# A change to a kernel

A Trainium2 kernel in Tile for eight cores. Each change is traced through the code before it is run; then its result is given, and at the end why.

## The inputs

From the reference program:

~~~python
kernel_name = 'mk_seq_postln_d1_jaxref_r4_2c2746'
_drawn_inputs = setup_float32
def setup_float32(seed: int=0):
    np.random.seed(seed)
    _w = jnp.asarray
    def _L0_attn_setup():
        import jax, jax.numpy as jnp
        import numpy as np
        D_MODEL = 256
        NUM_HEADS = 16
        HEAD_DIM = D_MODEL // NUM_HEADS
        key = jax.random.key(0)
        ks = jax.random.split(key, 5)
        B, S = (4, 512)
        x = jax.random.normal(ks[0], (B, S, D_MODEL), dtype=jnp.float32)
        scale = 1.0 / np.sqrt(D_MODEL)
        qkv_w = jax.random.normal(ks[1], (3 * D_MODEL, D_MODEL), dtype=jnp.float32) * scale
        qkv_b = jnp.zeros((3 * D_MODEL,), dtype=jnp.float32)
        out_w = jax.random.normal(ks[2], (D_MODEL, D_MODEL), dtype=jnp.float32) * scale
        out_b = jnp.zeros((D_MODEL,), dtype=jnp.float32)
        return {'x': x, 'qkv_w': qkv_w, 'qkv_b': qkv_b, 'out_w': out_w, 'out_b': out_b}
    _L0_attn_in = _L0_attn_setup()
    def _L0_ffn_setup():
        import jax, jax.numpy as jnp
        import numpy as np
        B, S, H = (2, 1024, 256)
        E, K, I = (8, 2, 352)
        key = jax.random.key(0)
        ks = jax.random.split(key, 9)
        sc = 0.02
        return {'hidden_states': jax.random.normal(ks[0], (B, S, H), jnp.float32), 'gate_w': jax.random.normal(ks[1], (E, H), jnp.float32) * sc, 'w_gate': jax.random.normal(ks[2], (E, H, I), jnp.float32) * sc, 'w_up': jax.random.normal(ks[3], (E, H, I), jnp.float32) * sc, 'w_down': jax.random.normal(ks[4], (E, I, H), jnp.float32) * sc, 'sw_gate': jax.random.normal(ks[5], (H, I), jnp.float32) * sc, 'sw_up': jax.random.normal(ks[6], (H, I), jnp.float32) * sc, 'sw_down': jax.random.normal(ks[7], (I, H), jnp.float32) * sc, 'shared_gate_w': jax.random.normal(ks[8], (1, H), jnp.float32) * sc}
    _L0_ffn_in = _L0_ffn_setup()
    _d = {'L0_attn_x': _L0_attn_in['x'], 'L0_attn_qkv_w': _L0_attn_in['qkv_w'], 'L0_attn_qkv_b': _L0_attn_in['qkv_b'], 'L0_attn_out_w': _L0_attn_in['out_w'], 'L0_attn_out_b': _L0_attn_in['out_b'], 'L0_ffn_gate_w': _L0_ffn_in['gate_w'], 'L0_ffn_w_gate': _L0_ffn_in['w_gate'], 'L0_ffn_w_up': _L0_ffn_in['w_up'], 'L0_ffn_w_down': _L0_ffn_in['w_down'], 'L0_ffn_sw_gate': _L0_ffn_in['sw_gate'], 'L0_ffn_sw_up': _L0_ffn_in['sw_up'], 'L0_ffn_sw_down': _L0_ffn_in['sw_down'], 'L0_ffn_shared_gate_w': _L0_ffn_in['shared_gate_w']}
    _x0 = _d['L0_attn_x']
    _d['L0_attn_x'] = jax.random.normal(jax.random.fold_in(jax.random.key(0), 1), (8, 1024, 256), dtype=_x0.dtype)
    del _x0
    return _d
def setup_float32(seed=0):
    import zlib
    import numpy as np
    out = dict(_drawn_inputs(seed))
    spreads = {'L0_attn_qkv_b': (0.0, 0.1), 'L0_attn_out_b': (0.0, 0.1)}
    factors = {'L0_ffn_gate_w': 4.616,
     'L0_ffn_w_gate': 4.053,
     'L0_ffn_w_up': 4.014,
     'L0_ffn_w_down': 4.003,
     'L0_ffn_sw_gate': 5.509,
     'L0_ffn_sw_up': 5.466,
     'L0_ffn_sw_down': 5.456,
     'L0_ffn_shared_gate_w': 8.0}
    for name, (base, spread) in spreads.items():
        noise = np.random.default_rng([zlib.crc32(name.encode()), seed]).standard_normal(out[name].shape)
        drawn = base * np.exp(spread * noise) if base else spread * noise
        out[name] = jnp.asarray(drawn.astype(out[name].dtype))
    for name, factor in factors.items():
        out[name] = (out[name] * factor).astype(out[name].dtype)
    return out
def setup_inputs():
    return {k: jnp.asarray(v).astype(jnp.bfloat16) for k, v in setup_float32(0).items()}
~~~

## The kernel

This version passes the check below.

~~~python
import concourse.bass as bass
import concourse.tile as tile
from concourse import mybir
F32 = mybir.dt.float32
BF16 = mybir.dt.bfloat16
AF = mybir.ActivationFunctionType
ALU = mybir.AluOpType
AX = mybir.AxisListType
S = 1024
D = 256
H = 16
E = 8
I = 352
T = 256
NB = S // T
GAMMA = 0.2
def input_shard_spec():
    return {"L0_attn_x": (("core_a", "core_b", "hbm"), None, None)}
def kernel(tc, ins, outs):
    nc = tc.nc
    x_d = ins["L0_attn_x"]
    out_d = outs[0]
    pools = []
    def pool(**kw):
        p = tc.tile_pool(**kw)
        pools.append(p)
        return p.__enter__()
    const = pool(name="const", bufs=1)
    work = pool(name="work", bufs=2)
    psum = pool(name="psum", bufs=1, space=bass.MemoryType.PSUM)
    x_sb = const.tile([128, 8, D], BF16, name="x_sb")
    qkvw = const.tile([128, 6, D], BF16, name="qkvw")
    wo_sb = const.tile([128, 2, D], BF16, name="wo_sb")
    gw_sb = const.tile([16, D], BF16, name="gw_sb")
    qkvb = const.tile([1, 3 * D], BF16, name="qkvb")
    outb = const.tile([1, D], BF16, name="outb")
    nc.vector.memset(gw_sb[:], 0.0)
    nc.sync.dma_start(out=x_sb[:], in_=x_d[0].rearrange("(n p) d -> p n d", p=128))
    nc.scalar.dma_start(out=qkvw[:], in_=ins["L0_attn_qkv_w"].rearrange("(n p) d -> p n d", p=128))
    nc.sync.dma_start(out=qkvb[:], in_=ins["L0_attn_qkv_b"][:].rearrange("(o d) -> o d", o=1))
    nc.sync.dma_start(out=wo_sb[:], in_=ins["L0_attn_out_w"].rearrange("(n p) d -> p n d", p=128))
    nc.sync.dma_start(out=outb[:], in_=ins["L0_attn_out_b"][:].rearrange("(o d) -> o d", o=1))
    nc.sync.dma_start(out=gw_sb[0:8, :], in_=ins["L0_ffn_gate_w"][:, :])
    nc.sync.dma_start(out=gw_sb[8:9, :], in_=ins["L0_ffn_shared_gate_w"][:, :])
    ident = const.tile([128, 128], BF16, name="ident")
    nc.gpsimd.memset(ident[:], 1.0)
    nc.gpsimd.affine_select(
        out=ident[:], in_=ident[:], compare_op=ALU.is_equal, fill=0.0, base=0,
        pattern=[[-1, 128]], channel_multiplier=1,
    )
    sel = const.tile([128, 128], BF16, name="sel")
    nc.vector.memset(sel[:], 0.0)
    for j in range(4):
        nc.vector.memset(sel[32 * j : 32 * j + 16, 32 * j + 16 : 32 * j + 17], -4.0 * GAMMA)
    ones_row = const.tile([1, 512], BF16, name="ones_row")
    nc.vector.memset(ones_row[:], 1.0)
    neghalf = const.tile([128, 4], F32, name="neghalf")
    nc.gpsimd.memset(neghalf[:], -0.5)
    wqT = const.tile([128, 2, H, 32], BF16, name="wqT")
    wkT = const.tile([128, 2, H, 32], BF16, name="wkT")
    nc.gpsimd.memset(wqT[:], 0.0)
    nc.gpsimd.memset(wkT[:], 0.0)
    qb = const.tile([1, H, 32], BF16, name="qb")
    kb = const.tile([1, H, 32], BF16, name="kb")
    nc.vector.memset(qb[:], 0.0)
    nc.vector.memset(kb[:], 0.0)
    nc.vector.memset(kb[:, :, 16:17], 1.0)
    nc.vector.tensor_copy(qb[:, :, 0:16], qkvb[:, 0:D].rearrange("o (h d) -> o h d", d=16))
    nc.vector.tensor_copy(kb[:, :, 0:16], qkvb[:, D : 2 * D].rearrange("o (h d) -> o h d", d=16))
    v_aug = const.tile([128, 8, H, 32], BF16, name="v_aug")
    nc.gpsimd.memset(v_aug[:, :, :, 16:32], 1.0)
    wg = const.tile([128, 2, 9, I], BF16, name="wg")
    wu = const.tile([128, 2, 9, I], BF16, name="wu")
    wd = const.tile([128, 9, 3, D], BF16, name="wd")
    for e in range(9):
        gsrc = ins["L0_ffn_w_gate"][e] if e < 8 else ins["L0_ffn_sw_gate"][:, :]
        usrc = ins["L0_ffn_w_up"][e] if e < 8 else ins["L0_ffn_sw_up"][:, :]
        dsrc = ins["L0_ffn_w_down"][e] if e < 8 else ins["L0_ffn_sw_down"]
        nc.sync.dma_start(out=wg[:, :, e, :], in_=gsrc.rearrange("(k p) i -> p k i", p=128))
        nc.sync.dma_start(out=wu[:, :, e, :], in_=usrc.rearrange("(k p) i -> p k i", p=128))
        nc.sync.dma_start(out=wd[:, e, 0:2, :], in_=dsrc[0:256, :].rearrange("(c p) h -> p c h", p=128))
        nc.sync.dma_start(out=wd[0:96, e, 2, :], in_=dsrc[256:352, :])
    def ps(tag, shape, dt=F32, bufs=1):
        return psum.tile(shape, dt, name=tag, tag=tag, bufs=bufs)
    xT = const.tile([128, 2, S], BF16, name="xT")
    wvT = const.tile([128, 2, D], BF16, name="wvT")
    for kc in range(2):
        t = ps("sc", [128, S], BF16, 2)
        for n in range(8):
            nc.tensor.transpose(t[:, n * 128 : (n + 1) * 128], x_sb[:, n, kc * 128 : (kc + 1) * 128], ident[:])
        (nc.vector.tensor_copy if kc == 0 else nc.scalar.copy)(xT[:, kc, :], t[:])
    for r, (dst, eng) in enumerate(((wqT, nc.vector.tensor_copy), (wkT, nc.scalar.copy), (None, nc.vector.tensor_copy))):
        t = ps("gu", [128, 2, D], BF16, 2)
        for kc in range(2):
            for n in range(2):
                nc.tensor.transpose(
                    t[:, kc, n * 128 : (n + 1) * 128], qkvw[:, 2 * r + n, kc * 128 : (kc + 1) * 128], ident[:]
                )
        if dst is None:
            eng(wvT[:], t[:])
        else:
            eng(dst[:, :, :, 0:16], t[:].rearrange("p k (h d) -> p k h d", d=16))
    qT = [const.tile([128, S], BF16, name=f"qT{g}") for g in range(4)]
    kT = [const.tile([128, S], BF16, name=f"kT{g}") for g in range(4)]
    def qk_group(g):
        for hf in range(2):
            cs = slice(hf * 512, hf * 512 + 512)
            kp = ps("gu", [128, 512], F32, 2)
            for kc in range(2):
                nc.tensor.matmul(
                    kp[:], wkT[:, kc, 4 * g : 4 * g + 4, :].rearrange("p h d -> p (h d)"), xT[:, kc, cs],
                    start=(kc == 0), stop=False,
                )
            nc.tensor.matmul(
                kp[:], kb[:, 4 * g : 4 * g + 4, :].rearrange("p h d -> p (h d)"), ones_row[:], start=False, stop=True
            )
            (nc.scalar.copy if g == 0 else nc.vector.tensor_copy)(kT[g][:, cs], kp[:])
        for hf in range(2):
            cs = slice(hf * 512, hf * 512 + 512)
            qp = ps("gu", [128, 512], F32, 2)
            for kc in range(2):
                nc.tensor.matmul(
                    qp[:], wqT[:, kc, 4 * g : 4 * g + 4, :].rearrange("p h d -> p (h d)"), xT[:, kc, cs],
                    start=(kc == 0), stop=False, skip_group_check=True,
                )
            nc.tensor.matmul(
                qp[:], qb[:, 4 * g : 4 * g + 4, :].rearrange("p h d -> p (h d)"), ones_row[:],
                start=False, stop=False, skip_group_check=True,
            )
            sq = work.tile([128, 512], BF16, name="sq")
            nc.scalar.activation(sq[:], qp[:], AF.Square)
            nc.tensor.matmul(qp[:], sel[:], sq[:], start=False, stop=True, skip_group_check=True)
            nc.vector.tensor_copy(qT[g][:, cs], qp[:])
    def v_proj():
        for n2 in range(4):
            vp = ps("y", [128, 2, D], F32, 1)
            for i in range(2):
                n = 2 * n2 + i
                for kc in range(2):
                    nc.tensor.matmul(
                        vp[:, i, :], xT[:, kc, n * 128 : (n + 1) * 128], wvT[:, kc, :],
                        start=(kc == 0), stop=False,
                    )
                nc.tensor.matmul(vp[:, i, :], ones_row[:, 0:128], qkvb[:, 2 * D : 3 * D], start=False, stop=True)
            nc.vector.tensor_copy(
                v_aug[:, 2 * n2 : 2 * n2 + 2, :, 0:16], vp[:].rearrange("p n (h d) -> p n h d", d=16)
            )
    woT = const.tile([128, 2, D], BF16, name="woT")
    gwT = const.tile([128, 2, 16], BF16, name="gwT")
    def late_weights():
        t = ps("gu", [128, 2, D], BF16, 2)
        for kc in range(2):
            for n in range(2):
                nc.tensor.transpose(
                    t[:, kc, n * 128 : (n + 1) * 128], wo_sb[:, n, kc * 128 : (kc + 1) * 128], ident[:]
                )
        nc.vector.tensor_copy(woT[:], t[:])
        t2 = ps("gu", [128, 2, 16], BF16, 2)
        for kc in range(2):
            nc.tensor.transpose(t2[:, kc, :], gw_sb[:, kc * 128 : (kc + 1) * 128], ident[0:16, 0:16])
        nc.vector.tensor_copy(gwT[:], t2[:])
    NT = T // 128
    KB = 512 // T
    def attention(b, cu):
        q0 = b * T
        for g in range(4):
            if b == 0 and g > 0:
                qk_group(g)
            pv = ps("pv", [128, T], F32, 1)
            for kk in range(8 // KB):
                pts = []
                for jp in range(2):
                    sc = ps("sc", [128, 2, KB, T], F32, 2)
                    for kb_ in range(KB):
                        k0 = (kk * KB + kb_) * 128
                        for jj in range(2):
                            r0 = 32 * (2 * jp + jj)
                            nc.tensor.matmul(
                                sc[:, jj, kb_, :], kT[g][r0 : r0 + 17, k0 : k0 + 128], qT[g][r0 : r0 + 17, q0 : q0 + T],
                                start=True, stop=True,
                            )
                    pt = work.tile([128, 2, KB, T], BF16, name="pt", bufs=8)
                    nc.scalar.activation(pt[:], sc[:], AF.Exp, scale=0.25)
                    pts.append(pt)
                for kb_ in range(KB):
                    kbi = kk * KB + kb_
                    for j in range(4):
                        nc.tensor.matmul(
                            pv[32 * j : 32 * j + 32, :], v_aug[:, kbi, 4 * g + j, :], pts[j // 2][:, j % 2, kb_, :],
                            start=(kbi == 0), stop=(kbi == 7), tile_position=(0, 32 * j),
                        )
            nc.vector.tensor_copy(cu[:, g, :], pv[:])
    def layernorm_stats(r, name):
        st = work.tile([128, NT, 6], F32, name=name + "st")
        mv = work.tile([128, NT, 2], F32, name=name + "mv")
        for i in range(NT):
            nc.vector.bn_stats(st[:, i, :], r[:, i, :])
            nc.vector.bn_aggr(mv[:, i, :], st[:, i, :])
        ve = work.tile([128, NT], F32, name=name + "ve")
        rs = work.tile([128, NT], F32, name=name + "rs")
        nc.gpsimd.tensor_scalar(ve[:], mv[:, :, 1], 1e-5, None, op0=ALU.add)
        nc.gpsimd.tensor_tensor(rs[:], ve[:], neghalf[:, 0:NT], op=ALU.pow)
        return mv, rs
    def post_attention(b, cu):
        x1 = work.tile([128, NT, D], F32, name="x1")
        r = work.tile([128, NT, D], F32, name="r")
        ctxT = work.tile([128, 2, T], BF16, name="ctxT")
        for i in range(NT):
            tp = ps("gu", [128, 4, 4, 32], BF16, 2)
            for g in range(4):
                nc.tensor.transpose(
                    tp[:, g, :, :].rearrange("p h d -> p (h d)"), cu[:, g, i * 128 : (i + 1) * 128], ident[:]
                )
            rec = work.tile([128, H, 1], F32, name="rec")
            tpv = tp[:].rearrange("p g h d -> p (g h) d")
            nc.vector.reciprocal(rec[:], tpv[:, :, 16:17])
            cn = work.tile([128, H, 16], BF16, name="cn")
            nc.vector.tensor_tensor(cn[:], tpv[:, :, 0:16], rec[:].to_broadcast([128, H, 16]), op=ALU.mult)
            tq = ps("gu", [128, 2, 128], BF16, 2)
            for kc in range(2):
                nc.tensor.transpose(
                    tq[:, kc, :], cn[:, 8 * kc : 8 * kc + 8, :].rearrange("p h d -> p (h d)"), ident[:]
                )
            nc.vector.tensor_copy(ctxT[:, :, i * 128 : (i + 1) * 128], tq[:])
        ap = ps("gu", [128, NT, D], F32, 2)
        for i in range(NT):
            for kc in range(2):
                nc.tensor.matmul(
                    ap[:, i, :], ctxT[:, kc, i * 128 : (i + 1) * 128], woT[:, kc, :], start=(kc == 0), stop=False
                )
            nc.tensor.matmul(ap[:, i, :], ones_row[:, 0:128], outb[:], start=False, stop=True)
        nc.vector.tensor_tensor(r[:], ap[:], x_sb[:, b * NT : (b + 1) * NT, :], op=ALU.add)
        mv, rs = layernorm_stats(r, "a")
        x1h = work.tile([128, NT, D], BF16, name="x1h")
        x1l = work.tile([128, NT, D], BF16, name="x1l")
        for i in range(NT):
            nc.vector.tensor_scalar(
                x1[:, i, :], r[:, i, :], mv[:, i, 0:1], rs[:, i : i + 1], op0=ALU.subtract, op1=ALU.mult
            )
        nc.gpsimd.tensor_copy(x1h[:], x1[:])
        nc.gpsimd.tensor_tensor(x1l[:], x1[:], x1h[:], op=ALU.subtract)
        x1T = work.tile([128, 2, T], BF16, name="x1T")
        x1Tl = work.tile([128, 2, T], BF16, name="x1Tl")
        for src, dst in ((x1h, x1T), (x1l, x1Tl)):
            tp = ps("gu", [128, 2, T], BF16, 2)
            for i in range(NT):
                for kc in range(2):
                    nc.tensor.transpose(
                        tp[:, kc, i * 128 : (i + 1) * 128], src[:, i, kc * 128 : (kc + 1) * 128], ident[:]
                    )
            nc.vector.tensor_copy(dst[:], tp[:])
        lp = ps("gu", [128, NT, 16], F32, 2)
        for i in range(NT):
            k = 0
            for src in (x1T, x1Tl):
                for kc in range(2):
                    nc.tensor.matmul(
                        lp[:, i, :], src[:, kc, i * 128 : (i + 1) * 128], gwT[:, kc, :], start=(k == 0), stop=(k == 3)
                    )
                    k += 1
        lg = work.tile([128, NT, 16], F32, name="lg")
        nc.vector.tensor_copy(lg[:], lp[:])
        m8 = work.tile([128, NT, 8], F32, name="m8")
        for i in range(NT):
            nc.vector.max(m8[:, i, :], lg[:, i, 0:8])
        ex = work.tile([128, NT, 8], F32, name="ex")
        mk = work.tile([128, NT, 8], F32, name="mk")
        nc.vector.tensor_tensor(ex[:], lg[:, :, 0:8], m8[:, :, 0:1].to_broadcast([128, NT, 8]), op=ALU.subtract)
        nc.vector.tensor_tensor(mk[:], lg[:, :, 0:8], m8[:, :, 1:2].to_broadcast([128, NT, 8]), op=ALU.is_ge)
        nc.scalar.activation(ex[:], ex[:], AF.Exp)
        th = work.tile([128, NT, 1], F32, name="th")
        nc.scalar.activation(th[:], lg[:, :, 8:9], AF.Tanh, scale=0.5)
        nc.vector.tensor_tensor(ex[:], ex[:], mk[:], op=ALU.mult)
        sm = work.tile([128, NT, 1], F32, name="sm")
        nc.vector.reduce_sum(sm[:], ex[:], axis=AX.X)
        nc.vector.tensor_scalar(sm[:], sm[:], 2.0, None, op0=ALU.mult)
        nc.vector.reciprocal(sm[:], sm[:])
        cw = work.tile([128, NT, 9], BF16, name="cw")
        nc.vector.tensor_tensor(cw[:, :, 0:8], ex[:], sm[:].to_broadcast([128, NT, 8]), op=ALU.mult)
        nc.vector.tensor_scalar(cw[:, :, 8:9], th[:], 0.25, 0.25, op0=ALU.mult, op1=ALU.add)
        cB = work.tile([128, 9, T], BF16, name="cB")
        per = 512 // T
        for e0 in range(0, 9, per):
            es = list(range(e0, min(9, e0 + per)))
            bp = ps("gu", [128, per, T], F32, 2)
            for k, e in enumerate(es):
                for i in range(NT):
                    nc.tensor.matmul(
                        bp[:, k, i * 128 : (i + 1) * 128], cw[:, i, e : e + 1].to_broadcast([128, 128]), ident[:],
                        start=True, stop=True,
                    )
            nc.vector.tensor_copy(cB[:, e0 : e0 + len(es), :], bp[:, 0 : len(es), :])
        xe = work.tile([128, 9, 2, T], BF16, name="xe")
        for e in range(9):
            nc.gpsimd.tensor_tensor(
                xe[:, e, :, :], x1T[:], cB[:, e : e + 1, :].to_broadcast([128, 2, T]), op=ALU.mult
            )
        return x1, x1T, xe
    def ffn(b, x1, x1T, xe):
        y = ps("y", [128, NT, D], F32, 1)
        first = True
        for e in range(9):
            for c in range(3):
                n = 128 if c < 2 else 96
                gu = ps("gu", [128, 2, T], F32, 2)
                for kc in range(2):
                    nc.tensor.matmul(
                        gu[:n, 0, :], wg[:, kc, e, c * 128 : c * 128 + n], x1T[:, kc, :], start=(kc == 0), stop=(kc == 1)
                    )
                for kc in range(2):
                    nc.tensor.matmul(
                        gu[:n, 1, :], wu[:, kc, e, c * 128 : c * 128 + n], xe[:, e, kc, :],
                        start=(kc == 0), stop=(kc == 1),
                    )
                th = work.tile([128, T], BF16, name="th_", bufs=3)
                a = work.tile([128, T], BF16, name="a_", bufs=3)
                h = work.tile([128, T], BF16, name="h_", bufs=3)
                nc.scalar.activation(th[:n], gu[:n, 0, :], AF.Tanh, scale=0.5)
                nc.vector.scalar_tensor_tensor(a[:n], th[:n], 1.0, gu[:n, 0, :], op0=ALU.add, op1=ALU.mult)
                nc.vector.tensor_tensor(h[:n], a[:n], gu[:n, 1, :], op=ALU.mult)
                last = e == 8 and c == 2
                for i in range(NT):
                    nc.tensor.matmul(
                        y[:, i, :], h[:n, i * 128 : (i + 1) * 128], wd[:n, e, c, :],
                        start=(first and i == 0), stop=last, skip_group_check=True,
                    )
                first = False
        r = work.tile([128, NT, D], F32, name="r2")
        nc.vector.tensor_tensor(r[:], y[:], x1[:], op=ALU.add)
        mv, rs = layernorm_stats(r, "f")
        o = const.tile([128, NT, D], BF16, name=f"o{b}")
        for i in range(NT):
            nc.vector.tensor_scalar(
                o[:, i, :], r[:, i, :], mv[:, i, 0:1], rs[:, i : i + 1], op0=ALU.subtract, op1=ALU.mult
            )
        every = const.tile([128, 8, NT * D], BF16, name=f"every{b}")
        with tc.collective(replica_groups=[list(range(8))], shared_outs=[every[:]], sems=1) as cc:
            (recv,) = cc.sems
            cc.remote_dma_broadcast_einops(
                every[:], o[:].rearrange("p n d -> p (n d)"), remote_sem=recv, repeat="R p f -> S p R f"
            )
            cc.wait_inc(recv, 16, acquire=[every[:]])
        for i in range(NT):
            nc.sync.dma_start(
                out=out_d[:, b * T + i * 128 : b * T + (i + 1) * 128, :].rearrange("r p d -> p r d"),
                in_=every[:].rearrange("p r (n d) -> p r n d", n=NT)[:, :, i, :],
            )
    qk_group(0)
    v_proj()
    for b in range(NB):
        cu = work.tile([128, 4, T], BF16, name="cu")
        attention(b, cu)
        if b == 0:
            late_weights()
        st = post_attention(b, cu)
        ffn(b, *st)
    for p in reversed(pools):
        p.__exit__(None, None, None)
~~~

## The check

Each version is built for the chip and then run in the instruction-level simulator with its race detector on. The run must end, and the outputs must be finite and agree with the reference within bounds. A version can fail by a data race, a semaphore race, a deadlock, NaN or inf, wrong values, a read of memory that it has not written, or a refusal by the build. The simulator fills memory that was never written with NaN and refuses most reads of bytes that still belong to an earlier tile. Tile gives a tile its slot at its first write; tiles of one tag take their slots in the order in which the code first writes them, while other ready work may be reordered; a deadlock over slots is found when the kernel is built.

## Change 1, to the kernel above

~~~diff
--- before.py
+++ after.py
@@ -11,8 +11,7 @@
 H = 16
 E = 8
 I = 352
-T = 256
-NB = S // T
+BLOCKS = [256, 256, 256, 128, 128]
 GAMMA = 0.2
 def input_shard_spec():
     return {"L0_attn_x": (("core_a", "core_b", "hbm"), None, None)}
@@ -80,17 +79,29 @@
         nc.sync.dma_start(out=wu[:, :, e, :], in_=usrc.rearrange("(k p) i -> p k i", p=128))
         nc.sync.dma_start(out=wd[:, e, 0:2, :], in_=dsrc[0:256, :].rearrange("(c p) h -> p c h", p=128))
         nc.sync.dma_start(out=wd[0:96, e, 2, :], in_=dsrc[256:352, :])
+    man = tc.manual_schedule(engines={mybir.EngineType.PE, mybir.EngineType.Activation, mybir.EngineType.DVE})
+    man.__enter__()
+    in_tail = [False]
+    flip = [0]
     def ps(tag, shape, dt=F32, bufs=1):
         return psum.tile(shape, dt, name=tag, tag=tag, bufs=bufs)
+    def ms(shape, dt=F32):
+        if in_tail[0]:
+            flip[0] += 1
+            if flip[0] % 2:
+                return ps("sc", shape, dt, 2)
+        return ps("m", shape, dt, 3)
     xT = const.tile([128, 2, S], BF16, name="xT")
     wvT = const.tile([128, 2, D], BF16, name="wvT")
     for kc in range(2):
         t = ps("sc", [128, S], BF16, 2)
         for n in range(8):
             nc.tensor.transpose(t[:, n * 128 : (n + 1) * 128], x_sb[:, n, kc * 128 : (kc + 1) * 128], ident[:])
-        (nc.vector.tensor_copy if kc == 0 else nc.scalar.copy)(xT[:, kc, :], t[:])
+        for hf in range(2):
+            cs = slice(hf * 512, hf * 512 + 512)
+            (nc.vector.tensor_copy if hf == 0 else nc.scalar.copy)(xT[:, kc, cs], t[:, cs])
     for r, (dst, eng) in enumerate(((wqT, nc.vector.tensor_copy), (wkT, nc.scalar.copy), (None, nc.vector.tensor_copy))):
-        t = ps("gu", [128, 2, D], BF16, 2)
+        t = ps("m", [128, 2, D], BF16, 3)
         for kc in range(2):
             for n in range(2):
                 nc.tensor.transpose(
@@ -102,38 +113,49 @@
             eng(dst[:, :, :, 0:16], t[:].rearrange("p k (h d) -> p k h d", d=16))
     qT = [const.tile([128, S], BF16, name=f"qT{g}") for g in range(4)]
     kT = [const.tile([128, S], BF16, name=f"kT{g}") for g in range(4)]
+    kz = [const.tile([128, S], BF16, name=f"kz{h}") for h in range(H)]
+    for h in range(H):
+        nc.gpsimd.memset(kz[h][:], 0.0)
+    def proj(p, w, b, g, cs, last):
+        for kc in range(2):
+            nc.tensor.matmul(
+                p[:], w[:, kc, 4 * g : 4 * g + 4, :].rearrange("p h d -> p (h d)"), xT[:, kc, cs],
+                start=(kc == 0), stop=False, skip_group_check=True,
+            )
+        nc.tensor.matmul(
+            p[:], b[:, 4 * g : 4 * g + 4, :].rearrange("p h d -> p (h d)"), ones_row[:],
+            start=False, stop=last, skip_group_check=True,
+        )
     def qk_group(g):
-        for hf in range(2):
-            cs = slice(hf * 512, hf * 512 + 512)
-            kp = ps("gu", [128, 512], F32, 2)
-            for kc in range(2):
-                nc.tensor.matmul(
-                    kp[:], wkT[:, kc, 4 * g : 4 * g + 4, :].rearrange("p h d -> p (h d)"), xT[:, kc, cs],
-                    start=(kc == 0), stop=False,
-                )
-            nc.tensor.matmul(
-                kp[:], kb[:, 4 * g : 4 * g + 4, :].rearrange("p h d -> p (h d)"), ones_row[:], start=False, stop=True
-            )
-            (nc.scalar.copy if g == 0 else nc.vector.tensor_copy)(kT[g][:, cs], kp[:])
-        for hf in range(2):
-            cs = slice(hf * 512, hf * 512 + 512)
-            qp = ps("gu", [128, 512], F32, 2)
-            for kc in range(2):
-                nc.tensor.matmul(
-                    qp[:], wqT[:, kc, 4 * g : 4 * g + 4, :].rearrange("p h d -> p (h d)"), xT[:, kc, cs],
-                    start=(kc == 0), stop=False, skip_group_check=True,
-                )
-            nc.tensor.matmul(
-                qp[:], qb[:, 4 * g : 4 * g + 4, :].rearrange("p h d -> p (h d)"), ones_row[:],
-                start=False, stop=False, skip_group_check=True,
-            )
-            sq = work.tile([128, 512], BF16, name="sq")
-            nc.scalar.activation(sq[:], qp[:], AF.Square)
-            nc.tensor.matmul(qp[:], sel[:], sq[:], start=False, stop=True, skip_group_check=True)
-            nc.vector.tensor_copy(qT[g][:, cs], qp[:])
+        cs = [slice(hf * 512, hf * 512 + 512) for hf in range(2)]
+        kp = ps("m", [128, 512], F32, 3)
+        proj(kp, wkT, kb, g, cs[0], True)
+        qp = [None, None]
+        qp[0] = ps("m", [128, 512], F32, 3)
+        proj(qp[0], wqT, qb, g, cs[0], False)
+        yield
+        (nc.scalar.copy if g == 0 else nc.vector.tensor_copy)(kT[g][:, cs[0]], kp[:])
+        sq = work.tile([128, 512], BF16, name="sq")
+        nc.scalar.activation(sq[:], qp[0][:], AF.Square)
+        kp = ps("m", [128, 512], F32, 3)
+        proj(kp, wkT, kb, g, cs[1], True)
+        yield
+        nc.tensor.matmul(qp[0][:], sel[:], sq[:], start=False, stop=True, skip_group_check=True)
+        (nc.scalar.copy if g == 0 else nc.vector.tensor_copy)(kT[g][:, cs[1]], kp[:])
+        for j in range(4):
+            nc.sync.dma_start(out=kz[4 * g + j][32 * j : 32 * j + 32, :], in_=kT[g][32 * j : 32 * j + 32, :])
+        qp[1] = ps("m", [128, 512], F32, 3)
+        proj(qp[1], wqT, qb, g, cs[1], False)
+        nc.vector.tensor_copy(qT[g][:, cs[0]], qp[0][:])
+        yield
+        sq = work.tile([128, 512], BF16, name="sq")
+        nc.scalar.activation(sq[:], qp[1][:], AF.Square)
+        yield
+        nc.tensor.matmul(qp[1][:], sel[:], sq[:], start=False, stop=True, skip_group_check=True)
+        nc.vector.tensor_copy(qT[g][:, cs[1]], qp[1][:])
     def v_proj():
         for n2 in range(4):
-            vp = ps("y", [128, 2, D], F32, 1)
+            vp = ps("m", [128, 2, D], F32, 3)
             for i in range(2):
                 n = 2 * n2 + i
                 for kc in range(2):
@@ -145,52 +167,23 @@
             nc.vector.tensor_copy(
                 v_aug[:, 2 * n2 : 2 * n2 + 2, :, 0:16], vp[:].rearrange("p n (h d) -> p n h d", d=16)
             )
+            yield
     woT = const.tile([128, 2, D], BF16, name="woT")
     gwT = const.tile([128, 2, 16], BF16, name="gwT")
     def late_weights():
-        t = ps("gu", [128, 2, D], BF16, 2)
+        t = ps("m", [128, 2, D], BF16, 3)
         for kc in range(2):
             for n in range(2):
                 nc.tensor.transpose(
                     t[:, kc, n * 128 : (n + 1) * 128], wo_sb[:, n, kc * 128 : (kc + 1) * 128], ident[:]
                 )
         nc.vector.tensor_copy(woT[:], t[:])
-        t2 = ps("gu", [128, 2, 16], BF16, 2)
+        yield
+        t2 = ps("m", [128, 2, 16], BF16, 3)
         for kc in range(2):
             nc.tensor.transpose(t2[:, kc, :], gw_sb[:, kc * 128 : (kc + 1) * 128], ident[0:16, 0:16])
         nc.vector.tensor_copy(gwT[:], t2[:])
-    NT = T // 128
-    KB = 512 // T
-    def attention(b, cu):
-        q0 = b * T
-        for g in range(4):
-            if b == 0 and g > 0:
-                qk_group(g)
-            pv = ps("pv", [128, T], F32, 1)
-            for kk in range(8 // KB):
-                pts = []
-                for jp in range(2):
-                    sc = ps("sc", [128, 2, KB, T], F32, 2)
-                    for kb_ in range(KB):
-                        k0 = (kk * KB + kb_) * 128
-                        for jj in range(2):
-                            r0 = 32 * (2 * jp + jj)
-                            nc.tensor.matmul(
-                                sc[:, jj, kb_, :], kT[g][r0 : r0 + 17, k0 : k0 + 128], qT[g][r0 : r0 + 17, q0 : q0 + T],
-                                start=True, stop=True,
-                            )
-                    pt = work.tile([128, 2, KB, T], BF16, name="pt", bufs=8)
-                    nc.scalar.activation(pt[:], sc[:], AF.Exp, scale=0.25)
-                    pts.append(pt)
-                for kb_ in range(KB):
-                    kbi = kk * KB + kb_
-                    for j in range(4):
-                        nc.tensor.matmul(
-                            pv[32 * j : 32 * j + 32, :], v_aug[:, kbi, 4 * g + j, :], pts[j // 2][:, j % 2, kb_, :],
-                            start=(kbi == 0), stop=(kbi == 7), tile_position=(0, 32 * j),
-                        )
-            nc.vector.tensor_copy(cu[:, g, :], pv[:])
-    def layernorm_stats(r, name):
+    def layernorm_stats(r, NT, name):
         st = work.tile([128, NT, 6], F32, name=name + "st")
         mv = work.tile([128, NT, 2], F32, name=name + "mv")
         for i in range(NT):
@@ -201,55 +194,50 @@
         nc.gpsimd.tensor_scalar(ve[:], mv[:, :, 1], 1e-5, None, op0=ALU.add)
         nc.gpsimd.tensor_tensor(rs[:], ve[:], neghalf[:, 0:NT], op=ALU.pow)
         return mv, rs
-    def post_attention(b, cu):
+    def post_attention(b, q0, T, cn, res):
+        NT = T // 128
         x1 = work.tile([128, NT, D], F32, name="x1")
         r = work.tile([128, NT, D], F32, name="r")
         ctxT = work.tile([128, 2, T], BF16, name="ctxT")
-        for i in range(NT):
-            tp = ps("gu", [128, 4, 4, 32], BF16, 2)
-            for g in range(4):
-                nc.tensor.transpose(
-                    tp[:, g, :, :].rearrange("p h d -> p (h d)"), cu[:, g, i * 128 : (i + 1) * 128], ident[:]
-                )
-            rec = work.tile([128, H, 1], F32, name="rec")
-            tpv = tp[:].rearrange("p g h d -> p (g h) d")
-            nc.vector.reciprocal(rec[:], tpv[:, :, 16:17])
-            cn = work.tile([128, H, 16], BF16, name="cn")
-            nc.vector.tensor_tensor(cn[:], tpv[:, :, 0:16], rec[:].to_broadcast([128, H, 16]), op=ALU.mult)
-            tq = ps("gu", [128, 2, 128], BF16, 2)
+        tq = ms([128, 2, T], BF16)
+        for i in range(NT):
             for kc in range(2):
                 nc.tensor.transpose(
-                    tq[:, kc, :], cn[:, 8 * kc : 8 * kc + 8, :].rearrange("p h d -> p (h d)"), ident[:]
+                    tq[:, kc, i * 128 : (i + 1) * 128], cn[:, i, 8 * kc : 8 * kc + 8, :].rearrange("p h d -> p (h d)"), ident[:]
                 )
-            nc.vector.tensor_copy(ctxT[:, :, i * 128 : (i + 1) * 128], tq[:])
-        ap = ps("gu", [128, NT, D], F32, 2)
+        nc.vector.tensor_copy(ctxT[:], tq[:])
+        yield
+        ap = ms([128, NT, D], F32)
         for i in range(NT):
             for kc in range(2):
                 nc.tensor.matmul(
                     ap[:, i, :], ctxT[:, kc, i * 128 : (i + 1) * 128], woT[:, kc, :], start=(kc == 0), stop=False
                 )
             nc.tensor.matmul(ap[:, i, :], ones_row[:, 0:128], outb[:], start=False, stop=True)
-        nc.vector.tensor_tensor(r[:], ap[:], x_sb[:, b * NT : (b + 1) * NT, :], op=ALU.add)
-        mv, rs = layernorm_stats(r, "a")
+        nc.vector.tensor_tensor(r[:], ap[:], x_sb[:, q0 // 128 : q0 // 128 + NT, :], op=ALU.add)
+        mv, rs = layernorm_stats(r, NT, "a")
+        yield
         x1h = work.tile([128, NT, D], BF16, name="x1h")
         x1l = work.tile([128, NT, D], BF16, name="x1l")
         for i in range(NT):
             nc.vector.tensor_scalar(
                 x1[:, i, :], r[:, i, :], mv[:, i, 0:1], rs[:, i : i + 1], op0=ALU.subtract, op1=ALU.mult
             )
-        nc.gpsimd.tensor_copy(x1h[:], x1[:])
+        nc.vector.tensor_copy(x1h[:], x1[:])
         nc.gpsimd.tensor_tensor(x1l[:], x1[:], x1h[:], op=ALU.subtract)
+        yield
         x1T = work.tile([128, 2, T], BF16, name="x1T")
         x1Tl = work.tile([128, 2, T], BF16, name="x1Tl")
         for src, dst in ((x1h, x1T), (x1l, x1Tl)):
-            tp = ps("gu", [128, 2, T], BF16, 2)
+            tp = ms([128, 2, T], BF16)
             for i in range(NT):
                 for kc in range(2):
                     nc.tensor.transpose(
                         tp[:, kc, i * 128 : (i + 1) * 128], src[:, i, kc * 128 : (kc + 1) * 128], ident[:]
                     )
             nc.vector.tensor_copy(dst[:], tp[:])
-        lp = ps("gu", [128, NT, 16], F32, 2)
+            yield
+        lp = ms([128, NT, 16], F32)
         for i in range(NT):
             k = 0
             for src in (x1T, x1Tl):
@@ -267,9 +255,11 @@
         mk = work.tile([128, NT, 8], F32, name="mk")
         nc.vector.tensor_tensor(ex[:], lg[:, :, 0:8], m8[:, :, 0:1].to_broadcast([128, NT, 8]), op=ALU.subtract)
         nc.vector.tensor_tensor(mk[:], lg[:, :, 0:8], m8[:, :, 1:2].to_broadcast([128, NT, 8]), op=ALU.is_ge)
+        yield
         nc.scalar.activation(ex[:], ex[:], AF.Exp)
         th = work.tile([128, NT, 1], F32, name="th")
         nc.scalar.activation(th[:], lg[:, :, 8:9], AF.Tanh, scale=0.5)
+        yield
         nc.vector.tensor_tensor(ex[:], ex[:], mk[:], op=ALU.mult)
         sm = work.tile([128, NT, 1], F32, name="sm")
         nc.vector.reduce_sum(sm[:], ex[:], axis=AX.X)
@@ -278,62 +268,83 @@
         cw = work.tile([128, NT, 9], BF16, name="cw")
         nc.vector.tensor_tensor(cw[:, :, 0:8], ex[:], sm[:].to_broadcast([128, NT, 8]), op=ALU.mult)
         nc.vector.tensor_scalar(cw[:, :, 8:9], th[:], 0.25, 0.25, op0=ALU.mult, op1=ALU.add)
-        cB = work.tile([128, 9, T], BF16, name="cB")
+        cB = work.tile([128, 9, T], BF16, name="cB", bufs=1)
+        xe = work.tile([128, 9, 2, T], BF16, name="xe")
         per = 512 // T
-        for e0 in range(0, 9, per):
-            es = list(range(e0, min(9, e0 + per)))
-            bp = ps("gu", [128, per, T], F32, 2)
-            for k, e in enumerate(es):
-                for i in range(NT):
-                    nc.tensor.matmul(
-                        bp[:, k, i * 128 : (i + 1) * 128], cw[:, i, e : e + 1].to_broadcast([128, 128]), ident[:],
-                        start=True, stop=True,
-                    )
-            nc.vector.tensor_copy(cB[:, e0 : e0 + len(es), :], bp[:, 0 : len(es), :])
-        xe = work.tile([128, 9, 2, T], BF16, name="xe")
-        for e in range(9):
-            nc.gpsimd.tensor_tensor(
-                xe[:, e, :, :], x1T[:], cB[:, e : e + 1, :].to_broadcast([128, 2, T]), op=ALU.mult
-            )
-        return x1, x1T, xe
-    def ffn(b, x1, x1T, xe):
-        y = ps("y", [128, NT, D], F32, 1)
-        first = True
-        for e in range(9):
-            for c in range(3):
-                n = 128 if c < 2 else 96
-                gu = ps("gu", [128, 2, T], F32, 2)
-                for kc in range(2):
-                    nc.tensor.matmul(
-                        gu[:n, 0, :], wg[:, kc, e, c * 128 : c * 128 + n], x1T[:, kc, :], start=(kc == 0), stop=(kc == 1)
-                    )
-                for kc in range(2):
-                    nc.tensor.matmul(
-                        gu[:n, 1, :], wu[:, kc, e, c * 128 : c * 128 + n], xe[:, e, kc, :],
-                        start=(kc == 0), stop=(kc == 1),
-                    )
+        prev = None
+        for e0 in range(0, 9 + per, per):
+            if e0 < 9:
+                es = list(range(e0, min(9, e0 + per)))
+                bp = ms([128, per, T], F32)
+                for k, e in enumerate(es):
+                    for i in range(NT):
+                        nc.tensor.matmul(
+                            bp[:, k, i * 128 : (i + 1) * 128], cw[:, i, e : e + 1].to_broadcast([128, 128]), ident[:],
+                            start=True, stop=True,
+                        )
+            if prev is not None:
+                pes, pbp = prev
+                nc.vector.tensor_copy(cB[:, pes[0] : pes[0] + len(pes), :], pbp[:, 0 : len(pes), :])
+                for e in pes:
+                    nc.gpsimd.tensor_tensor(
+                        xe[:, e, :, :], x1T[:], cB[:, e : e + 1, :].to_broadcast([128, 2, T]), op=ALU.mult
+                    )
+            prev = (es, bp)
+            yield
+        res.append((x1, x1T, xe))
+    def ffn(b, q0, T, res):
+        NT = T // 128
+        x1, x1T, xe = res[0]
+        y = ms([128, NT, D], F32)
+        units = [(e, c) for e in range(9) for c in range(3)]
+        n = len(units)
+        gus, hs = {}, {}
+        for k in range(n + 2):
+            if 1 <= k <= n:
+                e, c = units[k - 1]
+                m = 128 if c < 2 else 96
+                gu = gus.pop(k - 1)
                 th = work.tile([128, T], BF16, name="th_", bufs=3)
                 a = work.tile([128, T], BF16, name="a_", bufs=3)
                 h = work.tile([128, T], BF16, name="h_", bufs=3)
-                nc.scalar.activation(th[:n], gu[:n, 0, :], AF.Tanh, scale=0.5)
-                nc.vector.scalar_tensor_tensor(a[:n], th[:n], 1.0, gu[:n, 0, :], op0=ALU.add, op1=ALU.mult)
-                nc.vector.tensor_tensor(h[:n], a[:n], gu[:n, 1, :], op=ALU.mult)
-                last = e == 8 and c == 2
+                nc.scalar.activation(th[:m], gu[:m, 0, :], AF.Tanh, scale=0.5)
+                nc.vector.scalar_tensor_tensor(a[:m], th[:m], 1.0, gu[:m, 0, :], op0=ALU.add, op1=ALU.mult)
+                nc.vector.tensor_tensor(h[:m], a[:m], gu[:m, 1, :], op=ALU.mult)
+                hs[k - 1] = h
+            if k < n:
+                e, c = units[k]
+                m = 128 if c < 2 else 96
+                gu = ms([128, 2, T], F32)
+                for kc in range(2):
+                    nc.tensor.matmul(
+                        gu[:m, 0, :], wg[:, kc, e, c * 128 : c * 128 + m], x1T[:, kc, :], start=(kc == 0), stop=(kc == 1)
+                    )
+                for kc in range(2):
+                    nc.tensor.matmul(
+                        gu[:m, 1, :], wu[:, kc, e, c * 128 : c * 128 + m], xe[:, e, kc, :],
+                        start=(kc == 0), stop=(kc == 1),
+                    )
+                gus[k] = gu
+            if k >= 2:
+                e, c = units[k - 2]
+                m = 128 if c < 2 else 96
+                h = hs.pop(k - 2)
                 for i in range(NT):
                     nc.tensor.matmul(
-                        y[:, i, :], h[:n, i * 128 : (i + 1) * 128], wd[:n, e, c, :],
-                        start=(first and i == 0), stop=last, skip_group_check=True,
-                    )
-                first = False
+                        y[:, i, :], h[:m, i * 128 : (i + 1) * 128], wd[:m, e, c, :],
+                        start=(k == 2 and i == 0), stop=(k == n + 1), skip_group_check=True,
+                    )
+            yield
         r = work.tile([128, NT, D], F32, name="r2")
         nc.vector.tensor_tensor(r[:], y[:], x1[:], op=ALU.add)
-        mv, rs = layernorm_stats(r, "f")
-        o = const.tile([128, NT, D], BF16, name=f"o{b}")
+        mv, rs = layernorm_stats(r, NT, "f")
+        yield
+        o = work.tile([128, NT, D], BF16, name="o")
         for i in range(NT):
             nc.vector.tensor_scalar(
                 o[:, i, :], r[:, i, :], mv[:, i, 0:1], rs[:, i : i + 1], op0=ALU.subtract, op1=ALU.mult
             )
-        every = const.tile([128, 8, NT * D], BF16, name=f"every{b}")
+        every = work.tile([128, 8, NT * D], BF16, name="every")
         with tc.collective(replica_groups=[list(range(8))], shared_outs=[every[:]], sems=1) as cc:
             (recv,) = cc.sems
             cc.remote_dma_broadcast_einops(
@@ -342,17 +353,110 @@
             cc.wait_inc(recv, 16, acquire=[every[:]])
         for i in range(NT):
             nc.sync.dma_start(
-                out=out_d[:, b * T + i * 128 : b * T + (i + 1) * 128, :].rearrange("r p d -> p r d"),
+                out=out_d[:, q0 + i * 128 : q0 + (i + 1) * 128, :].rearrange("r p d -> p r d"),
                 in_=every[:].rearrange("p r (n d) -> p r n d", n=NT)[:, :, i, :],
             )
-    qk_group(0)
-    v_proj()
-    for b in range(NB):
-        cu = work.tile([128, 4, T], BF16, name="cu")
-        attention(b, cu)
-        if b == 0:
-            late_weights()
-        st = post_attention(b, cu)
-        ffn(b, *st)
+    banks = []
+    q0 = 0
+    for b, T in enumerate(BLOCKS):
+        KB = 512 // T
+        for g in range(4):
+            for kk in range(8 // KB):
+                for j in range(4):
+                    banks.append((b, q0, T, KB, g, kk, j))
+        q0 += T
+    PER = 2
+    steps = [banks[i : i + PER] for i in range(0, len(banks), PER)]
+    scs, pts = {}, {}
+    def emit_qk(s):
+        sc = ps("sc", [128, PER, 512], F32, 2)
+        for u in range(max(bk[3] for bk in steps[s])):
+            for n, (b, q0, T, KB, g, kk, j) in enumerate(steps[s]):
+                k0 = (kk * KB + u) * 128
+                o = sc[:, n, u * T : (u + 1) * T]
+                if b == 0:
+                    rows = slice(32 * j, 32 * j + 17)
+                    nc.tensor.matmul(o, kT[g][rows, k0 : k0 + 128], qT[g][rows, q0 : q0 + T], start=True, stop=True)
+                else:
+                    nc.tensor.matmul(o, kz[4 * g + j][:, k0 : k0 + 128], qT[g][:, q0 : q0 + T], start=True, stop=True)
+        scs[s] = sc
+    pvs, cns = {}, {}
+    done_blocks = []
+    def emit_pv(s):
+        pt = pts.pop(s)
+        for n, (b, q0, T, KB, g, kk, j) in enumerate(steps[s]):
+            NT = T // 128
+            if (b, g) not in pvs:
+                pvs[b, g] = ps("pv", [128, NT, 4, 17], F32, 1)
+            if b not in cns:
+                cns[b] = work.tile([128, NT, H, 16], BF16, name="cn")
+            pv = pvs[b, g]
+            for u in range(KB):
+                for i in range(NT):
+                    nc.tensor.matmul(
+                        pv[:, i, j, :], pt[:, n, u * T + i * 128 : u * T + i * 128 + 128],
+                        v_aug[:, kk * KB + u, 4 * g + j, 0:17],
+                        start=(kk == 0 and u == 0 and i == 0 and j == 0),
+                        stop=(kk == 8 // KB - 1 and u == KB - 1), skip_group_check=True,
+                    )
+            if kk == 8 // KB - 1 and j == 3:
+                rec = work.tile([128, NT, 4, 1], F32, name="rec")
+                nc.vector.reciprocal(rec[:], pv[:, :, :, 16:17])
+                nc.vector.tensor_tensor(
+                    cns[b][:, :, 4 * g : 4 * g + 4, :], pv[:, :, :, 0:16], rec[:].to_broadcast([128, NT, 4, 16]),
+                    op=ALU.mult,
+                )
+                if g == 3:
+                    done_blocks.append((b, q0, T))
+    def run_all(gen):
+        for _ in gen:
+            pass
+    run_all(qk_group(0))
+    vgen = v_proj()
+    side = [vgen, qk_group(1), qk_group(2), qk_group(3), late_weights()]
+    posts, ffns = [], []
+    def advance(gens, n=1):
+        while gens and n:
+            n -= 1
+            try:
+                next(gens[0])
+            except StopIteration:
+                gens.pop(0)
+    def fillers():
+        while done_blocks:
+            b, q0, T = done_blocks.pop(0)
+            res = []
+            posts.append(post_attention(b, q0, T, cns[b], res))
+            ffns.append([b, q0, T, res, None])
+        advance(posts)
+        if ffns and (ffns[0][4] is not None or ffns[0][3]):
+            f = ffns[0]
+            if f[4] is None:
+                f[4] = ffn(*f[:4])
+            try:
+                next(f[4])
+            except StopIteration:
+                ffns.pop(0)
+    emit_qk(0)
+    emit_qk(1)
+    next(vgen)
+    for s in range(len(steps)):
+        pt = work.tile([128, PER, 512], BF16, name="pt", bufs=6)
+        nc.scalar.activation(pt[:], scs.pop(s)[:], AF.Exp, scale=0.25)
+        pts[s] = pt
+        if s + 2 < len(steps):
+            emit_qk(s + 2)
+        if s < 3:
+            advance(side, 2)
+        elif side:
+            advance(side)
+        if s >= 1:
+            emit_pv(s - 1)
+        fillers()
+    emit_pv(len(steps) - 1)
+    in_tail[0] = True
+    while posts or ffns or done_blocks:
+        fillers()
+    man.__exit__(None, None, None)
     for p in reversed(pools):
         p.__exit__(None, None, None)
~~~

### Trace

1. The hunks, in order.
 - `BLOCKS = [256, 256, 256, 128, 128]` replaces `T` and `NB`.
 - `manual_schedule` is opened over PE, Activation and DVE. Helper `ms` gives tag `m` (3 slots), or alternately `sc` once `in_tail` is set.
 - `xT` evacuation is split into halves. Weight transposes move to tag `m`.
 - `kz`, 16 zeroed tiles, is filled by DMA from `kT`. `qk_group`, `v_proj` and `late_weights` become generators.
 - `post_attention` and `ffn` become generators. `cB` gets `bufs=1`. `y` moves to `ms`. `o` and `every` move from const to `work` (2 slots).
 - A global pipeline of `steps` emits scores, exp and `pv`. `pv` is now query-major, `[128, NT, 4, 17]`, tag `pv`, one slot. `fillers()` advances one post and one ffn generator per step.

2. PSUM total. `sc` is `[128, 2, 512]` F32, 4 KiB, two banks, two slots: four banks. `m` takes three banks. `pv` at NT=2 is 2·4·17·4 = 544 bytes, one bank. The sum is eight, which is all there are.

3. SBUF total, per partition. The const tiles sum to 121168 bytes, of which `kz` is 32768. The larger `work` tags, slots included, are: `sq` 2048, `pt` 12288, `cn` 2048, `x1` 4096, `r` 4096, `ctxT` 2048, `x1h`+`x1l` 4096, `x1T`+`x1Tl` 4096, `cB` 4608, `xe` 18432, `th_`/`a_`/`h_` 4608, `r2` 4096, `o` 2048, `every` 16384. That is 84992. The small tiles add about 1500 with padding. The total is near 207700, against about 208 KiB = 212992 usable. It fits.

4. Are `kT`, `qT` and `v_aug` written before their reads in emission order? `vgen` uses one `next` up front and four more including its end. Each `qk_group` uses five. By the end of s=5 there have been 6+3 = 9 calls: four for `vgen`, five for group 1. `emit_qk(8)`, the first step of g=1, is emitted at s=6. Group 1 is complete just in time. Groups 2 and 3 end at s=10 and s=15, needed at s=14 and s=22. `emit_pv(2)` at s=3 reads `v_aug` blocks 2 and 3, produced at s=0. All closed.

5. Does the `kz` product equal the old 17-row product? The DMA copies 32 rows of head j into a zeroed tile, after both halves of `kT` are emitted. Rows 17 to 31 come from zero columns of `wkT` and `kb`, so they are zero, and the other heads' rows meet zeros. The values agree.

6. Do different row tiles share a bank in block 0? `o = sc[:, n, u * T : (u + 1) * T]` sends n=0 to the first bank and n=1 to the second, and one step holds one j per bank. Every block has an even number of entries (64, 64, 64, 32, 32), so no step mixes blocks. Closed.

7. Does one `start` per `pv` tile suffice? The first matmul (kk=u=i=j=0) clears the bank's bits. The Trainium skill's PSUM page says a matmul without the flag overwrites where the bit is clear and adds where it is set. Columns of each (i, j) are disjoint, so each first write overwrites and later ones add. `y` relies on the same property: its i=1 half starts on cleared bits.

8. Can tag `m` jam? During overlap the live tiles are `y`, one `gu` and the previous `bp`, while PE wants a new `bp`. The previous `bp` is released by the DVE copy emitted right after, which depends only on earlier PE work and, for the one `cB` slot, on the previous block's gpsimd reads. DVE can therefore reach it while PE waits. No cycle arises there.

9. The `work` tags held across generators are `x1`, `x1T` and `xe`, two slots each. They are written in `post_attention` and read up to the end of `ffn`. Can a third block write before the first is released? The schedule has to be counted. T=256 gives KB=2, 4·4·4 = 64 entries, 32 steps; T=128 gives 16 steps. There are 128 steps. Blocks complete in `emit_pv(31)`, `(63)`, `(95)`, `(111)`, `(127)`, that is at s=32, 64, 96, 112 and after the loop; call the first tail filler 128.

10. Generator lengths. `post_attention` at T=256 yields after `ctxT`, after the stats, after `x1l`, after each of two transposes, before and after the activations, and six times in the `bp` loop (`range(0, 11, 2)`). That makes 13 yields, and `res.append` runs in the 14th call. At T=128 the loop gives four yields, 12 calls. `ffn` yields 29 times in its loop and once after the stats: 31 calls, with `nc.vector.tensor_tensor(r[:], y[:], x1[:], op=ALU.add)` in the 30th.

11. Running it:
 - Post 0 runs 32 to 45, ffn 0 45 to 75, `x1` read at 74.
 - Post 1 runs 64 to 77, ffn 1 77 to 107, `x1` read at 106.
 - Post 2 runs 96 to 109. Its `x1` write at 98 takes block 0's slot, free since 74. ffn 2 runs 109 to 139, `x1` read at 138.
 - Post 3 runs 112 to 123. Its `x1` write at 114 takes block 1's slot, free since 106. ffn 3 cannot start, because `fillers` advances only `ffns[0]`, which is ffn 2.
 - Post 4 starts at 128. Its third call, at 130, writes `x1` by `nc.vector.tensor_scalar`.

12. At 130 both `x1` slots are taken. Block 2's is needed by the DVE add at 138. Block 3's is needed by ffn 3, which starts after 139. The fifth `x1` thus waits for a DVE instruction emitted eight fillers later. DVE is among the engines in `tc.manual_schedule(engines=...)`, so it keeps the emission order, and the write at 130 stands in front of the add at 138. The write waits for the add, and the add is queued behind the write: a cycle on one engine.

13. Could something else release the slot? The blocks differ in NT, but the tag is the same name, `x1`, with the pool's `bufs=2`, and slots are sized to the maximum. `in_tail` changes only the PSUM tags. `x1T` has the same shape of trouble: block 4's DVE write comes at 131, while block 2's `x1T` is still read by PE at ffn 2's k=26, index 135. That unit's `gu` cycle also needs DVE work queued behind 130. The suspicion does not close.

14. Remaining places. `every` and `o` with two slots are reused across collectives that declare `shared_outs` and acquire on `recv`; the handshake lines are not printed. `cB` with one slot is read by gpsimd, which is not held to manual order, and those reads depend on earlier work. In the last `bp` pass `es` and `bp` are stale but unused.

15. Weighing. The arithmetic, banks and initial writes hold. The slot cycle at the fifth block follows from fixed trip counts and from in-order DVE, on every schedule that keeps that order, and it would be met when the kernel is built. The one reservation is that the body of `manual_schedule` is not printed. The forecast is a deadlock over the `x1` slots.

Verdict before the run: it deadlocks (chance of passing: 8 in 100).

### Result

The version deadlocked.

~~~text
concourse.bass_interp.DeadlockException: Deadlock detected!
Tile x1_3980 (needed by I-4028, InstTensorScalarPtr from kernel.py::223) is waiting for a slot of tag 'x1' (without tag= or offset=, a tile's tag is its name) of pool 'work' (bufs=2); all of that tag's slots are held by x1_2793, x1_3395.
If the tiles on a line above must be live at the same time, raise bufs= for their tag or give some of them another tag.
Core 0, ins I-4029, InstTensorCopy from kernel.py::226 deadlocked waiting for instruction I-4028, InstTensorScalarPtr from kernel.py::223 to complete in instruction I-4029
Core 0, ins I-4030, InstTensorTensor from kernel.py::227 deadlocked waiting for instruction I-4028, InstTensorScalarPtr from kernel.py::223 to complete in instruction I-4030
Core 0, ins I-4030, InstTensorTensor from kernel.py::227 deadlocked waiting for instruction I-4029, InstTensorCopy from kernel.py::226 to complete in instruction I-4030
Core 0, ins I-4035, InstTensorScalarPtr from kernel.py::311 deadlocked waiting for instruction I-4029, InstTensorCopy from kernel.py::226 to start in instruction I-4035
Core 0, ins I-4036, InstTensorTensor from kernel.py::312 deadlocked waiting for instruction I-4035, InstTensorScalarPtr from kernel.py::311 to complete in instruction I-4036
Core 0, ins I-4047, InstMatmult from kernel.py::235 deadlocked waiting for instruction I-4029, InstTensorCopy from kernel.py::226 to complete in instruction I-4047
Core 0, ins I-4048, InstMatmult from kernel.py::235 deadlocked waiting for instruction I-4029, InstTensorCopy from kernel.py::226 to complete in instruction I-4048
Core 0, ins I-4048, InstMatmult from kernel.py::235 deadlocked waiting for instruction I-4047, InstMatmult from kernel.py::235 to start in instruction I-4048
Core 0, ins I-4049, InstTensorCopy from kernel.py::238 deadlocked waiting for instruction I-4047, InstMatmult from kernel.py::235 to complete in instruction I-4049
Core 0, ins I-4049, InstTensorCopy from kernels/tile_own_6461deb8
~~~

## Trying a fix

Steps 11 to 13 found it: `x1_3980` is block 4's, and `x1_2793` and `x1_3395` are blocks 2 and 3. `x1T` and `xe` share the lifetime, and a third `xe` slot lacks room. A repair must hold each post back until fewer than two earlier blocks remain.

~~~diff
--- before.py
+++ after.py
@@ -429,5 +429,6 @@
             posts.append(post_attention(b, q0, T, cns[b], res))
             ffns.append([b, q0, T, res, None])
-        advance(posts)
+        if len(ffns) - len(posts) < 2:
+            advance(posts)
         if ffns and (ffns[0][4] is not None or ffns[0][3]):
             f = ffns[0]
~~~

Post 4 now starts at filler 140, after ffn 2 ends at 139, so `x1`, `x1T` and `xe` never need a third slot. Posts 0 to 3 see a difference of at most one and keep their places. In the tail, tag `m` peaks at three live tiles and `sc` at two. No space is added. The remaining risk is a fault hidden until now, mainly in the reused `every` slots across collectives or the race detector. Chance of passing: 82 in 100.

The patched version passed the check.

The run confirms that holding post 4 back clears the slot cycle; it was not run on a chip. The patch cures the fault and gives up post 4's overlap with ffn 2. "A repair must hold each post back" is too strong: `xe` needs no third slot, since block 4 would write it at 136, after its last read at 135. Third slots for `x1` and `x1T` take 3072 of about 5300 spare bytes; no run tested that.

## Why change 1 failed

The deciding rule comes from code and message: two slots, and an engine that keeps emission order. On such an engine, a write that waits for a slot cannot be passed by a later read on the same engine that would free it. In the kernel before the change each block's `ffn` was emitted before the next block's `post_attention`, so in emission order one `x1` was live at a time.

On a chip. The build stops while the instructions are being ordered, so no program exists and nothing reaches a chip.

The trace in hindsight. The forecast was right, and by the real cause. Steps 11 and 12 decided it: the trip counts of step 10 place block 4's `x1` write at filler 130 and the freeing add at 138, and the recount agrees. Step 12 rested on the unprinted body of `manual_schedule`, and step 15 said so; I-4035 waiting for I-4029 to start shows DVE keeping emission order. The overlap that step 13 found on `x1T` (write at 131, last read at 135) is absent from the patched version, since the gate moves that write to 143. Step 14's doubt about reuse of `every` is settled only for the simulator, by the patched version, where those lines stand unchanged.

To carry over. When blocks of unequal length are software-pipelined on engines held to emission order, count the filler at which each new block writes a tile that crosses generators, and the filler of the read that frees its slot. If all `bufs` slots are held, and every read that could free one is queued behind the write that waits, on the same in-order engine or through work that depends on it, the build deadlocks.
